# A change to a kernel

A Trainium2 kernel in raw Bass. Each change is traced through the code before it is run; then its result is given, and at the end why.

## The inputs

From the reference program:

~~~python
kernel_name = 'mk_seq_postln_d2_jaxref_r8_50f977'
~~~

The reference program's inputs, by name, type and shape:

~~~text
L0_attn_x: float32 [8, 512, 128]
L0_attn_Wq: float32 [128, 128]
L0_attn_Wm: float32 [128, 128]
L0_attn_W1: float32 [128, 256]
L0_attn_W2: float32 [256, 128]
L0_attn_g1: float32 [128]
L0_attn_b1: float32 [128]
L0_attn_g2: float32 [128]
L0_attn_b2: float32 [128]
L0_ffn_router_w: float32 [64, 128]
L0_ffn_w_gate: float32 [64, 128, 96]
L0_ffn_w_up: float32 [64, 128, 96]
L0_ffn_w_down: float32 [64, 96, 128]
L0_ffn_ws_gate_up: float32 [128, 192]
L0_ffn_ws_down: float32 [96, 128]
L1_attn_ln_w: float32 [128]
L1_attn_ln_b: float32 [128]
L1_attn_Wh: float32 [128, 512]
L1_attn_bh: float32 [512]
L1_attn_Wqk: float32 [128, 128]
L1_attn_bqk: float32 [128]
L1_attn_qk_w: float32 [4, 128]
L1_attn_qk_b: float32 [4, 128]
L1_attn_rel_table: float32 [32]
L1_attn_Wout: float32 [256, 128]
L1_attn_bout: float32 [128]
L1_ffn_Wg: float32 [8, 128]
L1_ffn_W1: float32 [8, 512, 128]
L1_ffn_b1: float32 [8, 512]
L1_ffn_Wo: float32 [128, 256]
L1_ffn_bo: float32 [128]
~~~

## The kernel

This version passes the check below. Parts that the changes do not touch are left out, as marked.

~~~python
import numpy as np
import concourse.bass as bass
from concourse import mybir
from contextlib import ExitStack
F32 = mybir.dt.float32
F32R = mybir.dt.float32r
I32 = mybir.dt.int32
U32 = mybir.dt.uint32
ALU = mybir.AluOpType
ACT = mybir.ActivationFunctionType
AX = mybir.AxisListType
P = 128
B, L, D = 8, 512, 128
T = B * L
NT = L // P
PAIRS = B // 2
EPS = 1e-5
H0, DH = 8, 16
ATTN_EPS = 1e-6
E0, K0N, F0, CAP = 64, 8, 96, 64
EP = E0 // 2
EP_EARLY = 12
ROW = D + E0
# ... lines 24 to 26 left out
G, HID, QK = 32, 256, 128
# ... lines 28 to 37 left out
def bcast_last(ap, n):
    shape = list(ap.shape) + [n]
    return ap.unsqueeze(len(shape) - 1).broadcast_to(shape)
def bcast_mid(ap, n):
    return ap.unsqueeze(1).broadcast_to([ap.shape[0], n, ap.shape[1]])
def bucket_runs():
# ... lines 44 to 53 left out
            runs[-1] = (runs[-1][0], runs[-1][1] + 1, b)
        else:
            runs.append((n, 1, b))
# ... lines 57 to 62 stand in the diff
        keep = {}
        def k(name, shape, dt=F32):
            keep[name] = sb("c_" + name, shape, dt)
# ... lines 66 to 79 left out
        self.setup_loaded = sem("c_setup_loaded")
        self.setup_skew = sem("c_setup_skew")
        self.setup_pool = sem("c_setup_pool")
        self.act_setup = sem("c_setup_act")
        self.setup_cols = sem("c_setup_cols")
        self.n_loads = 19
# ... lines 86 to 113 left out
    def setup_sync(self, sp):
# ... lines 115 to 125 left out
        assert len(loads) == self.n_loads
        for dst, src in loads:
            sp.dma_start(dst, src).then_inc(self.setup_loaded, 16)
    def setup_sync_skew(self, sp):
        k, G2 = self.k, 2 * G - 1
        sp.wait_ge(self.setup_pool, self.pool_ext)
        for j in range(G):
            sp.dma_start(self.skew[j:j + 1, :], k["ext"][0:1, 0:G2]).then_inc(self.setup_skew, 16)
        sp.wait_ge(self.setup_skew, 16 * G)
        src = bass.AP(tensor=self.skew.tensor, offset=G - 1, ap=[[G2 - 1, G], [1, G]])
        for q in range(P // G):
            sp.dma_start(k["biasT"][q * G:(q + 1) * G, q * G:(q + 1) * G], src).then_inc(self.setup_skew, 16)
    def setup_pool_early(self, pool):
        g, k = self.nc.gpsimd, self.k
        c = [0]
        def chain(ins):
            c[0] += 1
            ins.then_inc(self.setup_pool, 1)
            pool.wait_ge(self.setup_pool, c[0])
        pool.wait_ge(self.setup_loaded, 16 * self.n_loads)
        chain(g.memset(k["ext"][:, :], 0.0))
        for n0, cnt, b in bucket_runs():
            for n in range(n0, n0 + cnt):
                ins = g.tensor_scalar(k["ext"][:, G - 1 + n:G + n], k["rel"][:, b:b + 1], BIAS_SCALE, None, ALU.mult)
        chain(ins)
        self.pool_ext = c[0]
        chain(g.memset(k["biasT"][:, :], MASKED))
        self.pool_masked = c[0]
        chain(g.memset(k["ltmask"][:, :], 0.0))
        for q in range(P // G - 1):
            chain(g.memset(k["ltmask"][q * G:(q + 1) * G, (q + 1) * G:P], 1.0))
        g.memset(k["one11"][:, :], 1.0)
        g.memset(k["mhalf"][:, :], -0.5)
        g.memset(k["eps"][:, :], EPS)
        chain(g.memset(k["ones_f"][:, :], 1.0))
        g.tensor_copy(k["ones"][:, :], k["ones_f"][:, :])
        g.iota(k["iota8"][:, :], pattern=[[1, E1]], base=0, channel_multiplier=0, allow_small_or_imprecise_dtypes=True)
        chain(g.memset(k["sel_f"][:, :, :], 0.0))
        for o in (0, E1):
            chain(g.affine_select(out=k["sel_f"][:, :, :], in_=k["sel_f"][:, :, :], compare_op=ALU.not_equal, fill=1.0, base=-o,
                                  pattern=[[-1, E1], [0, P]], channel_multiplier=1))
        chain(g.tensor_copy(k["sel"][:, :, :], k["sel_f"][:, :, :]))
        g.tensor_copy(k["bout_hi"][:, :], k["bout"][:, :, :].rearrange("o j d -> o (j d)"))
        chain(g.tensor_copy(k["bo_hi"][:, :], k["bo16"][:, :]))
        g.tensor_tensor(k["bout_lo"][:, :], k["bout"][:, :, :].rearrange("o j d -> o (j d)"), k["bout_hi"][:, :].bitcast(F32), ALU.subtract)
        chain(g.tensor_tensor(k["bo_lo"][:, :], k["bo16"][:, :], k["bo_hi"][:, :].bitcast(F32), ALU.subtract))
        self.pool_consts = c[0]
        self.pool_chain = chain
        self.pool_c = c
# ... lines 175 to 194 left out
    def setup_pe(self, pe):
        t, k, bank = self.nc.tensor, self.k, self.bank
        pe.wait_ge(self.setup_loaded, 16 * self.n_loads)
        pe.wait_ge(self.setup_pool, self.pool_consts)
# ... lines 199 to 209 left out
    def setup_act(self, act):
        a, k, bank = self.nc.scalar, self.k, self.bank
        act.wait_ge(self.setup_cols, 1)
        a.copy(k["cols"][:, :], bank[3][:, 0:NROWS])
        a.copy(k["woT"][:, :, :], bank[3][:, 128:128 + 2 * D].rearrange("p (h d) -> p h d", h=2)).then_inc(self.act_setup, 1)
        act.wait_ge(self.setup_cols, 2)
        a.copy(k["vb"][:, :], bank[7][0:1, 0:HID])
        a.copy(k["bcols"][:, :], bank[3][:, 0:3]).then_inc(self.act_setup, 1)
    @staticmethod
    def bodies(eng, body):
        body(eng, 0, 1, r=0)
        body(eng, 1, 0, r=1, a=0)
        body(eng, 0, 1, r=2, a=1, f=0)
# ... lines 223 to 226 left out
        body(eng, 1, 0, r=B - 1, a=B - 2, f=B - 3, t=B - 4)
        body(eng, 0, 1, a=B - 1, f=B - 2, t=B - 3)
        body(eng, 1, 0, f=B - 1, t=B - 2)
        body(eng, 0, 1, t=B - 1)
    def sync(self, sp):
# ... lines 232 to 234 left out
        for q in range(4):
            if q >= 2:
                sp.wait_ge(s["w1_mm"], 2 * (q - 1))
            dst = b[f"g{q % 2}"][:, :, :].rearrange("p h l -> p (h l)").rearrange("p (n d) -> p n d", d=D)
            sp.dma_start(dst, self.inputs["W1e"][2 * q:2 * q + 2].rearrange("e (c p) d -> p (e c) d", p=P)).then_inc(self.w1_loaded[q % 2], 16)
        def body(sp, ur, ua, r=None, a=None, f=None, t=None):
# ... lines 241 to 252 left out
    def store_out(self, sp, f, u):
        dst = self.out_view[f] if isinstance(f, int) else self.out_view[bass.ds(f, 1)].rearrange("o p j d -> (o p) j d")
        sp.dma_start(dst, self.b[f"outb{u}"][:, :].rearrange("p (j d) -> p j d", d=D)).then_inc(self.out_stored[u], 16)
    def pool(self, pool):
        g, b, s, k = self.nc.gpsimd, self.b, self.s, self.k
        def rstd(name, n, step, at, done):
            var = b["mv_" + name][:, :].rearrange("p (j t) -> p j t", t=2)[:, :, 1]
# ... lines 260 to 269 left out
        def body(pool, ur, ua, r=None, a=None, f=None, t=None):
# ... lines 271 to 293 left out
            if r is not None:
# ... lines 295 to 297 left out
                mv = b["mv_r"][:, :].rearrange("p (j t) -> p j t", t=2)
                var = mv[:, :, 1]
# ... lines 300 to 320 left out
    def act(self, act):
        a_, b, s, k, bank = self.nc.scalar, self.b, self.s, self.k, self.bank
        cols, SIG = k["cols"], ACT.Sigmoid
        X, Y, Z = bank[5], bank[6], bank[7]
# ... lines 325 to 391 left out
    def dve(self, dve):
        v, b, s, k, bank = self.nc.vector, self.b, self.s, self.k, self.bank
        cols = k["cols"]
        X, Y, Z = bank[5], bank[6], bank[7]
# ... lines 396 to 401 left out
        def stats(name, src, n):
            st = b["st_" + name][:, :].rearrange("p (j t) -> p j t", t=6)
            mv = b["mv_" + name][:, :].rearrange("p (j t) -> p j t", t=2)
# ... lines 405 to 412 left out
        def norm(name, dst, src, rs, done):
            mv = b["mv_" + name][:, :].rearrange("p (j t) -> p j t", t=2)
# ... lines 415 to 418 left out
        def prod(a, step, src, dst, bias=None):
# ... lines 420 to 425 left out
        def half(f, kk):
            e, h = divmod(kk, 2)
            dve.wait_ge(s["sig"], 16 * f + (kk + 1))
            dve.wait_ge(s["a_mm"], 16 * f + (kk + 1))
            if h == 0 and e >= 3:
                dve.wait_ge(s["acc"], 7 * f + (e - 2))
            if h == 0 and e < 2 and not first(f):
                dve.wait_ge(s["acc"], 7 * f + (e - 1))
            col = 21 + 4 * e + h
            v.scalar_tensor_tensor(out=b[f"g{e % 2}"][:, h, :], in0=bank[2 * (kk % 2) + 1][:, :], scalar=cols[:, col:col + 1],
                                   in1=b[f"sg{kk % 2}"][:, :], op0=ALU.add, op1=ALU.mult).then_inc(s["g"], 1)
        def weigh(f, uf, e):
            dve.wait_ge(s["g"], 16 * f + (2 * e + 2))
            dve.wait_ge(s["cb_mm"], 8 * f + (e + 1))
            dst = b[f"acc{uf}"] if e == 0 else b[f"g{e % 2}"]
# ... lines 441 to 462 left out
                ins = v.tensor_tensor(b["mask"][:, :], b["zap"][:, :], b["lgs"][:, :], ALU.not_equal)
# ... lines 464 to 558 left out
    def pe(self, pe):
        t, b, s, k, bank = self.nc.tensor, self.b, self.s, self.k, self.bank
        X, Y, Z = bank[5], bank[6], bank[7]
        ident = self.ident
        def split3(dst, w_hi, w_lo, x_hi, x_lo, start=True, stop=True):
# ... lines 564 to 593 left out
        def body(pe, ur, ua, r=None, a=None, f=None, t=None):
# ... lines 595 to 598 left out
            for q in range(2 * E1):
# ... lines 600 to 618 left out
                if t_ is not None and q == AT["out"]:
                    pe.wait_ge(s["acc"], 7 * t_ + 7)
                    cb, acc = b[f"combT{ua}"], b[f"acc{ua}"]
                    for j in range(NT):
                        tok = slice(j * P, (j + 1) * P)
                        dst = Y[:, j * D:(j + 1) * D]
# ... lines 625 to 629 left out
                if a is not None:
                    if q == AT["v"]:
                        pe.wait_ge(s["prod5"], 5 * a + 2)
                        for j in (2, 3, 0, 1):
                            if j == 0 and t_ is not None:
                                pe.wait_ge(s["y4"], t_ + 1)
                            dst = (Y, Z)[j // 2][:, (j % 2) * HID:(j % 2 + 1) * HID]
# ... lines 637 to 645 left out
                    if q == AT["sim"]:
# ... lines 647 to 654 left out
                        t.matmul(Z[:, 384:512], b["lk"][:, 2 * P:3 * P], b["lq"][:, 3 * P:L], start=True, stop=True).then_inc(s["off_mm"], 1)
                    if q == AT["off"]:
                        pe.wait_ge(s["t1"], a + 1)
                        t.matmul(X[:, 0:256], b["lk"][:, P:2 * P], b["lq"][:, 2 * P:L], start=True, stop=True).then_inc(s["off_mm"], 1)
# ... lines 659 to 684 left out
                    if q == AT["lg"]:
# ... lines 686 to 690 left out
                        ins.then_inc(s["lg_mm"], 1)
        self.bodies(pe, body)
def build(nc, x_in, Wq, Wm, W1, W2, g1, b1, g2, b2, router_w, w_gate, w_up, w_down, ws_gate_up, ws_down,
          ln_w, ln_b, Wh, bh, Wqk, bqk, qk_w, qk_b, rel_table, Wout, bout, Wg, W1e, b1e, Wo, bo, out):
    ctx = ExitStack()
    with ctx:
        def scope():
            return ExitStack()
        def sb(name, shape, dt=F32, where=ctx):
            return where.enter_context(nc.sbuf_tensor(name, shape, dt))
        def sem(name):
            return ctx.enter_context(nc.semaphore(name))
        table = nc.dram_tensor("token_rows", (T + 1, ROW), F32, kind="Internal").ap()
        contrib = nc.dram_tensor("routed_rows", (NKEY, D), F32, kind="Internal").ap()
        ident = sb("ident", [P, P])
# ... lines 706 to 711 left out
        C = StageC(nc, sb, sem, None)
        AB = scope()
        x1T_all = sb("x1T_all", [P, T], where=AB)
# ... lines 715 to 718 left out
        keyT = sb("keyT", [P, T // 2], where=AB)
# ... lines 720 to 732 left out
        A = scope()
# ... lines 734 to 737 left out
        rw_sb = sb("rw_sb", [E0, D], where=A)
        rwT = sb("rwT", [P, E0], where=A)
        g1_bc = sb("g1_bc", [P, D], where=A)
        g2_bc = sb("g2_bc", [P, D], where=A)
        b12_bc = sb("b12_bc", [P, 2, D], where=A)
        headmask = sb("headmask", [P, D + H0], where=A)
        reset = sb("reset", [P, NT * E0], where=A)
# ... lines 745 to 751 stand in the diff
            for name, cols in dict(x=NT * D, xT=L, feat=NT * D, e=NT * D, featT=L, hT=2 * L, r=NT * D,
                                   lg=NT * E0, zap=NT * E0, mask=NT * E0, ex=NT * E0, incl=NT * E0,
                                   stats=12 * NT, mv=4 * NT, rstd=2 * NT, stats3=6 * NT, mv3=2 * NT, rstd3=NT,
                                   z=NT * H0, kvm=D + H0, top=NT * 8, esum=NT, q=NT * (D + 4), xw=NT * ROW).items():
                s[name] = sb(f"{name}_{u}", [P, cols], where=A)
            s["x1T"] = s["hT"][:, 0:L]
            s["msg"], s["msgT"], s["m2T"], s["a1"], s["a2"] = s["e"], s["xT"], s["featT"], s["feat"], s["e"]
# ... lines 759 to 761 left out
        wgu_l = sb("wgu_late", [P, 2 * (EP - EP_EARLY), 2, F0], where=late)
        wd_l = sb("wd_late", [F0, 2 * (EP - EP_EARLY), D], where=late)
        late.close()
        AB.close()
        C.buffers(sb)
        bank = [ctx.enter_context(nc.psum_tensor(f"bank{k}", [P, 512], F32)) for k in range(8)]
# ... lines 768 to 774 stand in the diff
        x_loaded = [sem(f"x_loaded{u}") for u in range(2)]
        xw_stored = [sem(f"xw_stored{u}") for u in range(2)]
        gathered = [sem(f"gathered{m}") for m in range(8)]
        x_view = x_in.rearrange("b (j p) d -> b p j d", p=P)
        table_view = table[0:T, :].rearrange("(b j p) r -> b p j r", j=NT, p=P)
        zero_view = contrib.rearrange("(n p f) d -> n p (f d)", p=P, f=ZCOLS // D)
        NZ = NKEY * D // (P * ZCOLS)
        def tiles(ap, w=D):
            return ap.rearrange("p (j d) -> p j d", d=w)
        base_rows = base_all[:, :, :].rearrange("p b (j d) -> p b j d", d=D)
# ... lines 785 to 826 left out
        C.bank, C.ident, C.landing, C.base_all = bank, ident, landing, base_all
        C.rows_scattered, C.y_sb = s_["rows_scattered"], s_["y_sb"]
        C.skew = nc.dram_tensor("bias_rows", (G, 2 * G - 1), F32, kind="Internal").ap()
        C.contrib_view = contrib.rearrange("(b j p k) d -> b p j (k d)", j=NT, p=P, k=K0N)
        C.out_view = out.rearrange("b (j p) d -> b p j d", p=P)
        C.inputs = dict(Wq=Wq, ln_w=ln_w, ln_b=ln_b, Wh=Wh, bh=bh, Wqk=Wqk, bqk=bqk, qk_w=qk_w, qk_b=qk_b, rel_table=rel_table,
                        Wout=Wout, bout=bout, Wg=Wg, W1e=W1e, b1e=b1e, Wo=Wo, bo=bo)
        block = ctx.enter_context(nc.Block())
        @block.gpsimd
        def _(pool):
            g = nc.gpsimd
            count = [0]
            def chain(ins):
                count[0] += 1
                ins.then_inc(s_["pool_setup"], 1)
                pool.wait_ge(s_["pool_setup"], count[0])
# ... lines 843 to 852 left out
            g.affine_select(out=hi, in_=hi, compare_op=ALU.is_ge, fill=0.0, base=DH - 1, pattern=[[DH, H0]], channel_multiplier=-1).then_inc(s_["consts_ready"], 1)
            chain(g.memset(reset[:, :], 1.0))
            chain(g.memset(tiles(reset[:, :], E0)[:, :, 0:1], 0.0))
            for u in range(2):
                g.memset(tiles(S[u]["q"][:, :], D + 4)[:, :, D:D + 4], 1.0).then_inc(s_["consts_ready"], 1)
                g.iota(keyc[u][:, :], pattern=[[-K0N * P, NT], [0, E0]], base=NKEY + 1 - K0N * L * PAIRS * u, channel_multiplier=-K0N,
                       allow_small_or_imprecise_dtypes=True).then_inc(s_["consts_ready"], 1)
            g.memset(epsc[:, :], EPS)
            g.memset(mhalf[:, :], -0.5).then_inc(s_["consts_ready"], 1)
# ... lines 862 to 900 stand in the diff
                g.tensor_tensor(shs[u], sgs[u], sus[u], ALU.mult).then_inc(s_["sh_sb"], 1)
            def base_sum(b, n, u):
                pool.wait_ge(s_["ysh_sb"], n)
                dst = base_all[:, b, :] if isinstance(b, int) else base_all[:, bass.ds(b, 1), :].rearrange("p o d -> p (o d)")
                g.tensor_tensor(dst, dst, yss[u], ALU.add).then_inc(s_["base_sb"], 1)
            for u in range(2):
                pool.wait_ge(xw_stored[u], 32 * PAIRS + 16)
# ... lines 908 to 917 left out
            pool.wait_ge(s_["x1T_kept"], B)
            pool.wait_ge(s_["base_sb"], B)
            pool.wait_ge(s_["zeros_written"], 16 * (NZ + 1))
            for m in range(EP):
                if m >= 8:
                    pool.wait_ge(gathered[m % 8], 16 * (m // 8))
                g.indirect_dma_start(rows_all[:, m * ROW:(m + 1) * ROW], None, table,
                                     bass.IndirectOffsetOnAxis(ap=tok_row[:, m:m + 1], axis=0)).then_inc(gathered[m % 8], 16)
# ... lines 926 to 932 left out
        def _(sp):
            for u in range(2):
                sp.dma_start(tiles(S[u]["x"][:, :]), x_view[PAIRS * u]).then_inc(x_loaded[u], 16)
# ... lines 936 to 940 left out
            for dst, src in smalls:
                sp.dma_start(dst, src).then_inc(s_["weights_ready"], 16)
            C.setup_sync(sp)
            sp.wait_ge(s_["zero_tile"], 1)
# ... lines 945 to 969 stand in the diff
        def _(act):
            a = nc.scalar
            act.wait_ge(s_["weights_ready"], 16 * 11)
            n = 2 * EP_EARLY
            act.dma_start(wgu_e[:, :, 0, :], w_gate[0:n].rearrange("e p f -> p e f")).then_inc(s_["early_weights"], 16)
            act.dma_start(wgu_e[:, :, 1, :], w_up[0:n].rearrange("e p f -> p e f")).then_inc(s_["early_weights"], 16)
            act.dma_start(wd_e[:, :, :], w_down[0:n].rearrange("e p f -> p e f")).then_inc(s_["early_weights"], 16)
            act.wait_ge(s_["zero_tile"], 1)
# ... lines 978 to 1029 stand in the diff
                n = KL // 2
                act.dma_start(wgu_l[:, k:k + n, 0, :], w_gate[e0:e0 + n].rearrange("e p f -> p e f")).then_inc(s_["late_weights"], 16)
                act.dma_start(wgu_l[:, k:k + n, 1, :], w_up[e0:e0 + n].rearrange("e p f -> p e f")).then_inc(s_["late_weights"], 16)
                act.dma_start(wd_l[:, k:k + n, :], w_down[e0:e0 + n].rearrange("e p f -> p e f")).then_inc(s_["late_weights"], 16)
            C.setup_act(act)
            act.wait_ge(s_["zeros_written"], 16 * (NZ + 1))
            def shared_up(n, u):
                act.wait_ge(s_["sg_mm"], n)
                a.activation(sgs[u], bank[4 * u][0:F0, :], ACT.Silu)
                a.copy(sus[u], bank[4 * u + 1][0:F0, :]).then_inc(s_["su_sb"], 1)
            def shared_down(n, u):
                act.wait_ge(s_["ysh_mm"], n)
                a.copy(yss[u], bank[4 * u + 2][:, :]).then_inc(s_["ysh_sb"], 1)
# ... lines 1043 to 1051 left out
            for m in range(EP):
                act.wait_ge(s_["xgT_mm"], m + 1)
                a.copy(xgT[m % 2][:, :], bank[m % 2][:, 0:P]).then_inc(s_["xgT_sb"], 1)
# ... lines 1055 to 1057 left out
            C.act(act)
        @block.vector
        def _(dve):
            v = nc.vector
            v.memset(landing(), 0.0).then_inc(s_["keyT_mm"], 1)
            v.memset(landing(), 0.0).then_inc(s_["keyT_sb"], 1)
# ... lines 1064 to 1090 stand in the diff
                    mv = tiles(s["mv"][:, :], 2)
                    for k in range(2):
# ... lines 1093 to 1095 left out
                    dve.wait_ge(s_["st1"], n)
                    v.memset(landing(), 0.0)
# ... lines 1098 to 1105 stand in the diff
                        for j in range(NT):
# ... lines 1107 to 1113 stand in the diff
                    dve.wait_ge(s_["xr2"], n)
                    for k, src in enumerate(("a1", "a2")):
                        for j in range(NT):
                            c = slice(j * D, (j + 1) * D)
                            ins = v.scalar_tensor_tensor(out=s["r"][:, c], in0=s[src][:, c], scalar=s["rstd"][:, NT * k + j:NT * k + j + 1],
# ... lines 1119 to 1124 stand in the diff
                        ins = v.bn_stats(st[:, j, :], s["r"][:, j * D:(j + 1) * D])
                    ins.then_inc(s_["st3"], 1)
                    dve.wait_ge(s_["st3"], n)
                    v.memset(landing(), 0.0)
# ... lines 1129 to 1135 stand in the diff
                    dve.wait_ge(xw_stored[u], 32 * i + 16)
# ... lines 1137 to 1144 stand in the diff
                    for j in range(NT):
                        ins = v.max(top[:, j, :], lg[:, j, :])
                    ins.then_inc(s_["pick_step"], 1)
                    dve.wait_ge(s_["pick_step"], 3 * n - 2)
                    v.tensor_tensor(tiles(s["ex"][:, :], E0), lg, bcast_last(top[:, :, 0], E0), ALU.subtract).then_inc(s_["d_sb"], 1)
                    for j in range(NT):
                        ins = v.match_replace(tiles(s["zap"][:, :], E0)[:, j, :], top[:, j, :], lg[:, j, :], NEG)
                    ins.then_inc(s_["pick_step"], 1)
                    dve.wait_ge(s_["pick_step"], 3 * n - 1)
# ... lines 1154 to 1161 stand in the diff
                    dve.wait_ge(s_["soft_step"], 3 * n - 2)
                    v.tensor_reduce(s["esum"][:, :], tiles(s["ex"][:, :], E0), AX.X, ALU.add).then_inc(s_["soft_step"], 1)
                    dve.wait_ge(s_["soft_step"], 3 * n - 1)
# ... lines 1165 to 1170 stand in the diff
                ins.then_inc(s_["round_done"], 1)
                dve.wait_ge(s_["round_done"], rounds[0])
            dve.wait_ge(s_["keyT_sb"], PAIRS + 1)
            for r in range(CAP // 8):
                step(v.max(cand[:, 8 * r:8 * r + 8], keyT[:, :]))
                if r < CAP // 8 - 1:
                    step(v.match_replace(keyT[:, :], cand[:, 8 * r:8 * r + 8], keyT[:, :], 0.0))
# ... lines 1178 to 1183 left out
            v.tensor_scalar(slot_key[:, :], slot_key[:, :], -1.0, float(NKEY), ALU.mult, ALU.add).then_inc(s_["slots_sb"], 1)
# ... lines 1185 to 1190 left out
            for m in range(EP):
# ... lines 1192 to 1194 left out
                v.tensor_tensor(hexp[m % 2][:, :], sil[m % 2][:, :], bank[2 + m % 2][0:F0, P:2 * P], ALU.mult).then_inc(s_["hexp_sb"], 1)
# ... lines 1196 to 1200 left out
        def _(pe):
            t = nc.tensor
            def transposes(dst, src, w=D):
                for j in range(NT):
                    ins = t.transpose(dst[:, j * P:(j + 1) * P], src[:, j * w:j * w + P], ident[:, :])
                return ins
            pe.wait_ge(s_["consts_ready"], 8)
# ... lines 1208 to 1233 stand in the diff
                        ft = s["featT"][:, j * P:(j + 1) * P]
# ... lines 1235 to 1278 stand in the diff
                xs = x1T_all[:, b * L:(b + 1) * L] if isinstance(b, int) else x1T_all[:, bass.ds(b * L, L)]
                t.matmul(bank[4 * u][0:F0, :], wsgu_sb[:, 0:F0], xs, start=True, stop=True)
# ... lines 1281 to 1286 left out
            pe.wait_ge(s_["x1T_kept"], B)
# ... lines 1288 to 1297 left out
            pe.wait_ge(s_["ysh_sb"], B)
            t.transpose(bank[6][0:CAP, 0:E0], slot_key[:, :], ident[0:E0, 0:E0]).then_inc(s_["slotT_mm"], 1)
            pe.wait_ge(s_["early_weights"], 16 * 3)
            for m in range(EP + 2):
                if m == EP_EARLY:
                    pe.wait_ge(s_["late_weights"], 16 * 12)
                if m < EP:
                    pe.wait_ge(gathered[m % 8], 16 * (m // 8 + 1))
                    t.transpose(bank[m % 2][:, 0:P], rows_all[:, m * ROW:m * ROW + D], ident[:, :]).then_inc(s_["xgT_mm"], 1)
# ... lines 1307 to 1329 left out
~~~

## The check

Each version is built for the chip and then run in the instruction-level simulator with its race detector on. The run must end, and the outputs must be finite and agree with the reference within bounds. A version can fail by a data race, a semaphore race, a deadlock, NaN or inf, wrong values, a read of memory that it has not written, or a refusal by the build. The simulator fills memory that was never written with NaN and refuses most reads of bytes that still belong to an earlier tile. The race detector takes semaphore waits and drains, with what follows from them, as order. Queue order serves between TensorE's matmuls and transposes, except in the row-tile case below; on another engine it does not order a compute instruction's write after an earlier compute instruction's read, whatever the distance. It also counts as data races, when nothing orders them, two engines on one PSUM bank and 32-partition quadrant, reads included; two matmuls from different row tiles of one tiling mode into one bank and quadrant; and two Pool instructions in which different Q7 cores both read or both write the same 16 partitions, the cores being counted from each operand's start partition. A wait on an engine's compute instruction covers its earlier compute instructions. Most reads of SBUF or PSUM bytes last written under another tensor's name are refused, padding included.

## Change 1, to the kernel above

~~~diff
--- before.py
+++ after.py
@@ -57,6 +57,14 @@
     return runs
 def first(f):
     return isinstance(f, int) and f == 0
+def stage_a(eng, half):
+    half(eng, p1=(0, 0))
+    half(eng, p1=(0, 1), p2=(0, 0))
+    with eng.Fori(0, PAIRS - 1) as i:
+        half(eng, p1=(i + 1, 0), p2=(i, 1))
+        half(eng, p1=(i + 1, 1), p2=(i + 1, 0), keys=i)
+    half(eng, p2=(PAIRS - 1, 1))
+    half(eng, keys=PAIRS - 1)
 class StageC:
     def __init__(self, nc, sb, sem, region):
         self.nc = nc
@@ -745,7 +753,7 @@
         mhalf = sb("mhalf", [P, 2 * NT], where=A)
         epsc = sb("epsc", [P, 2 * NT], where=A)
         keyc = [sb(f"keyc{u}", [P, NT * E0], where=A) for u in range(2)]
-        keys = sb("keys", [P, NT, 2, E0], where=A)
+        keys_sb = sb("keys", [P, NT, 2, E0], where=A)
         S = []
         for u in range(2):
             s = {}
@@ -768,7 +776,7 @@
         names = """consts_ready weights_ready zero_tile zeros_written xT_mm xT_sb q_mm negq eq feat_sb featT_mm kv_mm featT_sb kvm_sb
         num_mm z_step msg_sb msgT_mm msgT_sb m2T_mm m2T_sb hT_mm hT1_sb mlp_mm st1 mv1 var_eps rstd1
         xr1 xr2 centred r_step st3 mv3 rstd3 x1_sb x1T_mm x1T_sb x1T_kept lg_mm lg_sb pick_step soft_step
-        d_sb ex_sb w_sb incl_sb ka_sb key_sb keyT_mm keyT_sb rwT_mm rwT_sb pool_setup late_weights early_weights
+        d_sb ex_sb w_sb incl_sb ka_sb key_sb keyc_sb keyT_mm keyT_sb rwT_mm rwT_sb pool_setup late_weights early_weights
         round_done slots_sb slotT_mm slot_index sg_mm su_sb sh_sb ysh_mm ysh_sb base_sb
         xgT_mm xgT_sb gu_mm sil_sb hexp_sb y_mm y_sb rows_scattered""".split()
         s_ = {n: sem(n) for n in names}
@@ -862,39 +870,43 @@
             pool.wait_ge(s_["weights_ready"], 16 * 11)
             g.tensor_tensor(b12_bc[:, 0, :], b12_bc[:, 0, :], b12_bc[:, 1, :], ALU.add).then_inc(s_["consts_ready"], 1)
             pool.wait_ge(s_["consts_ready"], 8)
-            C.setup_pool_early(pool)
-            with pool.Fori(0, PAIRS) as i:
-                for u in range(2):
+            def half(pool, p1=None, p2=None, keys=None):
+                if p2:
+                    i, u = p2
+                    s, n = S[u], 2 * i + (u + 1)
+                    pool.wait_ge(s_["mv1"], n)
+                    var = tiles(s["mv"][:, :], 2)[:, :, 1]
+                    g.tensor_tensor(s["rstd"][:, :], var, epsc[:, :], ALU.add).then_inc(s_["var_eps"], 1)
+                    pool.wait_ge(s_["var_eps"], 2 * n - 1)
+                    g.tensor_tensor(s["rstd"][:, :], s["rstd"][:, :], mhalf[:, :], ALU.pow).then_inc(s_["rstd1"], 1)
+                    pool.wait_ge(s_["mv3"], n)
+                    var = tiles(s["mv3"][:, :], 2)[:, :, 1]
+                    g.tensor_tensor(s["rstd3"][:, :], var, epsc[:, 0:NT], ALU.add).then_inc(s_["var_eps"], 1)
+                    pool.wait_ge(s_["var_eps"], 2 * n)
+                    g.tensor_tensor(s["rstd3"][:, :], s["rstd3"][:, :], mhalf[:, 0:NT], ALU.pow).then_inc(s_["rstd3"], 1)
+                if p1:
+                    i, u = p1
                     s, n = S[u], 2 * i + (u + 1)
                     pool.wait_ge(x_loaded[u], 16 * i + 16)
                     g.tensor_tensor(s["r"][:, :], s["x"][:, :], s["x"][:, :], ALU.add).then_inc(s_["xr1"], 1)
                     pool.wait_ge(s_["xr1"], n)
                     g.tensor_tensor(tiles(s["r"][:, :]), tiles(s["r"][:, :]), bcast_mid(b12_bc[:, 0, :], NT), ALU.add).then_inc(s_["xr2"], 1)
-                for u in range(2):
-                    s, n = S[u], 2 * i + (u + 1)
-                    pool.wait_ge(s_["mv1"], n)
-                    var = tiles(s["mv"][:, :], 2)[:, :, 1]
-                    g.tensor_tensor(s["rstd"][:, :], var, epsc[:, :], ALU.add).then_inc(s_["var_eps"], 1)
-                    pool.wait_ge(s_["var_eps"], 4 * i + (u + 1))
-                    g.tensor_tensor(s["rstd"][:, :], s["rstd"][:, :], mhalf[:, :], ALU.pow).then_inc(s_["rstd1"], 1)
-                for u in range(2):
-                    s, n = S[u], 2 * i + (u + 1)
-                    pool.wait_ge(s_["mv3"], n)
-                    var = tiles(s["mv3"][:, :], 2)[:, :, 1]
-                    g.tensor_tensor(s["rstd3"][:, :], var, epsc[:, 0:NT], ALU.add).then_inc(s_["var_eps"], 1)
-                    pool.wait_ge(s_["var_eps"], 4 * i + (u + 3))
-                    g.tensor_tensor(s["rstd3"][:, :], s["rstd3"][:, :], mhalf[:, 0:NT], ALU.pow).then_inc(s_["rstd3"], 1)
-                for u in range(2):
+                if p2:
+                    i, u = p2
                     s, n = S[u], 2 * i + (u + 1)
                     pool.wait_ge(s_["x1T_sb"], n)
-                    g.tensor_copy(x1T_all[:, bass.ds(i * L + u * (T // 2), L)], S[u]["x1T"]).then_inc(s_["x1T_kept"], 1)
+                    seq = i + PAIRS * u
+                    kept = x1T_all[:, seq * L:(seq + 1) * L] if isinstance(i, int) else x1T_all[:, bass.ds(i * L + u * (T // 2), L)]
+                    g.tensor_copy(kept, s["x1T"]).then_inc(s_["x1T_kept"], 1)
                     pool.wait_ge(s_["incl_sb"], n)
                     g.tensor_tensor(s["incl"][:, :], keyc[u][:, :], s["incl"][:, :], ALU.subtract).then_inc(s_["ka_sb"], 1)
-                    g.tensor_scalar(keyc[u][:, :], keyc[u][:, :], float(-K0N * L), None, ALU.add)
                     pool.wait_ge(s_["ka_sb"], n)
                     pool.wait_ge(s_["keyT_mm"], i + 1)
-                    g.tensor_tensor(keys[:, :, u, :], tiles(s["incl"][:, :], E0), tiles(s["mask"][:, :], E0), ALU.mult).then_inc(s_["key_sb"], 1)
-                    pool.wait_ge(s_["key_sb"], n)
+                    g.tensor_tensor(keys_sb[:, :, u, :], tiles(s["incl"][:, :], E0), tiles(s["mask"][:, :], E0), ALU.mult).then_inc(s_["key_sb"], 1)
+                    g.tensor_scalar(keyc[u][:, :], keyc[u][:, :], float(-K0N * L), None, ALU.add).then_inc(s_["keyc_sb"], 1)
+                    pool.wait_ge(s_["keyc_sb"], n)
+            stage_a(pool, half)
+            C.setup_pool_early(pool)
             C.setup_pool_late(pool)
             def shared_product(n, u):
                 pool.wait_ge(s_["su_sb"], n)
@@ -945,25 +957,25 @@
             sp.dma_start(table[T:T + 1, :], zeros[0:1, 0:ROW]).then_inc(s_["zeros_written"], 16)
             for k in range(2 * (PAIRS - 1), NZ):
                 sp.dma_start(zero_view[k], zeros).then_inc(s_["zeros_written"], 16)
+            def load_next(i, u):
+                sp.wait_ge(s_["xT_mm"], 2 * i + u + 1)
+                sp.wait_ge(s_["xr1"], 2 * i + u + 1)
+                sp.dma_start(tiles(S[u]["x"][:, :]), x_view[bass.ds(i + (PAIRS * u + 1), 1)].rearrange("o p j d -> (o p) j d")).then_inc(x_loaded[u], 16)
+            def store(i, u, at):
+                xw = tiles(S[u]["xw"][:, :], ROW)
+                sp.wait_ge(s_["x1_sb"], 2 * i + u + 1)
+                sp.wait_ge(s_["w_sb"], 2 * i + u + 1)
+                sp.dma_start(table_view[at].rearrange("o p j d -> (o p) j d"), xw).then_inc(xw_stored[u], 16)
+                sp.dma_start(base_rows[:, at].rearrange("p o j d -> p (o j) d"), xw[:, :, 0:D]).then_inc(xw_stored[u], 16)
             with sp.Fori(0, PAIRS - 1) as i:
-                for u in range(2):
-                    sp.wait_ge(s_["xT_mm"], 2 * i + u + 1)
-                    sp.wait_ge(s_["xr1"], 2 * i + u + 1)
-                    sp.dma_start(tiles(S[u]["x"][:, :]), x_view[bass.ds(i + (PAIRS * u + 1), 1)].rearrange("o p j d -> (o p) j d")).then_inc(x_loaded[u], 16)
+                load_next(i, 0)
                 for k in range(2):
                     sp.dma_start(zero_view[bass.ds(2 * i + k, 1)].rearrange("o p f -> (o p) f"), zeros).then_inc(s_["zeros_written"], 16)
-                for u in range(2):
-                    sp.wait_ge(s_["x1_sb"], 2 * i + u + 1)
-                    sp.wait_ge(s_["w_sb"], 2 * i + u + 1)
-                    xw = tiles(S[u]["xw"][:, :], ROW)
-                    sp.dma_start(table_view[bass.ds(i + PAIRS * u, 1)].rearrange("o p j d -> (o p) j d"), xw).then_inc(xw_stored[u], 16)
-                    sp.dma_start(base_rows[:, bass.ds(i + PAIRS * u, 1)].rearrange("p o j d -> p (o j) d"), xw[:, :, 0:D]).then_inc(xw_stored[u], 16)
-            for u in range(2):
-                sp.wait_ge(s_["x1_sb"], 2 * (PAIRS - 1) + u + 1)
-                sp.wait_ge(s_["w_sb"], 2 * (PAIRS - 1) + u + 1)
-                xw = tiles(S[u]["xw"][:, :], ROW)
-                sp.dma_start(table_view[PAIRS - 1 + PAIRS * u], xw).then_inc(xw_stored[u], 16)
-                sp.dma_start(base_rows[:, PAIRS - 1 + PAIRS * u], xw[:, :, 0:D]).then_inc(xw_stored[u], 16)
+                load_next(i, 1)
+                store(i, 0, bass.ds(i, 1))
+                store(i, 1, bass.ds(i + PAIRS, 1))
+            store(PAIRS - 1, 0, slice(PAIRS - 1, PAIRS))
+            store(PAIRS - 1, 1, slice(2 * PAIRS - 1, 2 * PAIRS))
             C.setup_sync_skew(sp)
             C.sync(sp)
         @block.scalar
@@ -978,52 +990,49 @@
             act.wait_ge(s_["rwT_mm"], 1)
             a.copy(rwT[:, :], bank[2][:, 0:E0]).then_inc(s_["rwT_sb"], 1)
             act.wait_ge(s_["consts_ready"], 8)
-            with act.Fori(0, PAIRS) as i:
-                for u in range(2):
-                    n = 2 * i + (u + 1)
+            def half(act, p1=None, p2=None, keys=None):
+                if p1:
+                    i, u = p1
+                    s, n = S[u], 2 * i + (u + 1)
                     act.wait_ge(s_["xT_mm"], n)
-                    a.copy(S[u]["xT"][:, :], bank[4 * u][:, :]).then_inc(s_["xT_sb"], 1)
-                for u in range(2):
-                    s, n = S[u], 2 * i + (u + 1)
+                    a.copy(s["xT"][:, :], bank[4 * u][:, :]).then_inc(s_["xT_sb"], 1)
                     act.wait_ge(s_["q_mm"], n)
                     a.activation(s["e"][:, :], bank[4 * u + 1][:, :], ACT.Relu, scale=-1.0).then_inc(s_["negq"], 1)
                     a.copy(tiles(s["q"][:, :], D + 4)[:, :, 0:D], tiles(bank[4 * u + 1][:, :]))
                     act.wait_ge(s_["negq"], n)
                     a.activation(s["e"][:, :], s["e"][:, :], ACT.Exp, scale=-1.0).then_inc(s_["eq"], 1)
-                for u in range(2):
-                    s, n = S[u], 2 * i + (u + 1)
+                if keys is not None:
+                    act.wait_ge(s_["keyT_mm"], keys + 2)
+                    dst = keyT[:, keys * L:(keys + 1) * L] if isinstance(keys, int) else keyT[:, bass.ds(keys * L, L)]
+                    a.copy(dst, bank[3][:, :]).then_inc(s_["keyT_sb"], 1)
+                if p1:
                     act.wait_ge(s_["featT_mm"], n)
                     a.copy(s["featT"][:, :], bank[4 * u][:, :]).then_inc(s_["featT_sb"], 1)
-                for u in range(2):
-                    s, n = S[u], 2 * i + (u + 1)
                     act.wait_ge(s_["msgT_mm"], n)
                     a.copy(s["msgT"][:, :], bank[4 * u][:, :]).then_inc(s_["msgT_sb"], 1)
-                for u in range(2):
-                    s, n = S[u], 2 * i + (u + 1)
+                if p2:
+                    v, m = p2[1], 2 * p2[0] + (p2[1] + 1)
+                    act.wait_ge(s_["x1T_mm"], m)
+                    a.copy(S[v]["x1T"], bank[4 * v][:, :]).then_inc(s_["x1T_sb"], 1)
+                if p1:
                     act.wait_ge(s_["m2T_mm"], n)
                     a.copy(s["m2T"][:, :], bank[4 * u + 2][:, :]).then_inc(s_["m2T_sb"], 1)
-                for u in range(2):
-                    s, n = S[u], 2 * i + (u + 1)
+                if p2:
+                    act.wait_ge(s_["lg_mm"], m)
+                    a.copy(S[v]["lg"][:, :], bank[4 * v + 1][:, 0:NT * E0]).then_inc(s_["lg_sb"], 1)
+                if p1:
                     act.wait_ge(s_["hT_mm"], n)
+                    if not first(i):
+                        act.wait_ge(s_["x1T_kept"], n - 2)
                     a.activation(s["hT"][:, 0:L], bank[4 * u][:, :], ACT.Relu)
                     a.activation(s["hT"][:, L:2 * L], bank[4 * u + 3][:, :], ACT.Relu).then_inc(s_["hT1_sb"], 1)
-                for u in range(2):
-                    n = 2 * i + (u + 1)
-                    act.wait_ge(s_["x1T_mm"], n)
-                    a.copy(S[u]["x1T"], bank[4 * u][:, :]).then_inc(s_["x1T_sb"], 1)
-                for u in range(2):
-                    s, n = S[u], 2 * i + (u + 1)
-                    act.wait_ge(s_["lg_mm"], n)
-                    a.copy(s["lg"][:, :], bank[4 * u + 1][:, 0:NT * E0]).then_inc(s_["lg_sb"], 1)
-                for u in range(2):
-                    s, n = S[u], 2 * i + (u + 1)
-                    act.wait_ge(s_["d_sb"], n)
-                    a.activation(s["ex"][:, :], s["ex"][:, :], ACT.Exp).then_inc(s_["ex_sb"], 1)
-                act.wait_ge(s_["keyT_mm"], i + 2)
-                a.copy(keyT[:, bass.ds(i * L, L)], bank[3][:, :]).then_inc(s_["keyT_sb"], 1)
+                if p2:
+                    act.wait_ge(s_["d_sb"], m)
+                    a.activation(S[v]["ex"][:, :], S[v]["ex"][:, :], ACT.Exp).then_inc(s_["ex_sb"], 1)
+            stage_a(act, half)
             for u in range(2):
                 act.wait_ge(xw_stored[u], 32 * PAIRS + 16)
-            act.wait_ge(s_["key_sb"], B)
+            act.wait_ge(s_["keyc_sb"], B)
             KL = EP - EP_EARLY
             for k in range(0, 2 * KL, KL // 2):
                 e0 = 2 * EP_EARLY + k
@@ -1064,27 +1073,9 @@
             for u in range(2):
                 v.memset(landing(), 0.0).then_inc(xw_stored[u], 16)
             dve.wait_ge(s_["consts_ready"], 8)
-            with dve.Fori(0, PAIRS) as i:
-                for u in range(2):
-                    s, n = S[u], 2 * i + (u + 1)
-                    dve.wait_ge(s_["eq"], n)
-                    v.scalar_tensor_tensor(out=s["feat"][:, :], in0=bank[4 * u + 1][:, :], scalar=0.0, in1=s["e"][:, :],
-                                           op0=ALU.max, op1=ALU.add).then_inc(s_["feat_sb"], 1)
-                for u in range(2):
-                    s, n = S[u], 2 * i + (u + 1)
-                    dve.wait_ge(s_["kv_mm"], n)
-                    v.tensor_tensor(s["kvm"][:, 0:D], bank[4 * u + 2][:, 0:D], headmask[:, 0:D], ALU.mult)
-                    v.tensor_scalar(s["kvm"][:, D:D + H0], headmask[:, D:D + H0], bank[4 * u + 2][:, D:D + 1], None, ALU.mult).then_inc(s_["kvm_sb"], 1)
-                for u in range(2):
-                    s, n = S[u], 2 * i + (u + 1)
-                    dve.wait_ge(s_["num_mm"], n)
-                    v.tensor_scalar(s["z"][:, :], bank[4 * u + 2][:, 256:256 + NT * H0], ATTN_EPS, None, ALU.add).then_inc(s_["z_step"], 1)
-                    dve.wait_ge(s_["z_step"], 2 * n - 1)
-                    v.reciprocal(s["z"][:, :], s["z"][:, :]).then_inc(s_["z_step"], 1)
-                    dve.wait_ge(s_["z_step"], 2 * n)
-                    v.tensor_tensor(s["msg"][:, :].rearrange("p (a c) -> p a c", c=DH), bank[4 * u + 1][:, :].rearrange("p (a c) -> p a c", c=DH),
-                                    bcast_last(s["z"][:, :], DH), ALU.mult).then_inc(s_["msg_sb"], 1)
-                for u in range(2):
+            def half(dve, p1=None, p2=None, keys=None):
+                if p2:
+                    i, u = p2
                     s, n = S[u], 2 * i + (u + 1)
                     dve.wait_ge(s_["mlp_mm"], n)
                     st = tiles(s["stats"][:, :], 6)
@@ -1098,8 +1089,6 @@
                     for k in range(2 * NT):
                         ins = v.bn_aggr(mv[:, k, :], st[:, k, :])
                     ins.then_inc(s_["mv1"], 1)
-                for u in range(2):
-                    s, n = S[u], 2 * i + (u + 1)
                     mv = tiles(s["mv"][:, :], 2)
                     dve.wait_ge(s_["mv1"], n)
                     for k, dst, gain in ((0, "a1", g1_bc), (1, "a2", g2_bc)):
@@ -1107,7 +1096,14 @@
                             ins = v.scalar_tensor_tensor(out=s[dst][:, j * D:(j + 1) * D], in0=bank[4 * u + 1 + k][:, j * D:(j + 1) * D],
                                                          scalar=mv[:, NT * k + j, 0:1], in1=gain[:, :], op0=ALU.subtract, op1=ALU.mult)
                     ins.then_inc(s_["centred"], 1)
-                for u in range(2):
+                if p1:
+                    i, u = p1
+                    s, n = S[u], 2 * i + (u + 1)
+                    dve.wait_ge(s_["eq"], n)
+                    v.scalar_tensor_tensor(out=s["feat"][:, :], in0=bank[4 * u + 1][:, :], scalar=0.0, in1=s["e"][:, :],
+                                           op0=ALU.max, op1=ALU.add).then_inc(s_["feat_sb"], 1)
+                if p2:
+                    i, u = p2
                     s, n = S[u], 2 * i + (u + 1)
                     dve.wait_ge(s_["centred"], n)
                     dve.wait_ge(s_["rstd1"], n)
@@ -1119,6 +1115,15 @@
                                                          in1=s["r"][:, c], op0=ALU.mult, op1=ALU.add)
                         ins.then_inc(s_["r_step"], 1)
                         dve.wait_ge(s_["r_step"], 2 * n - 1 + k)
+                if p1:
+                    i, u = p1
+                    s, n = S[u], 2 * i + (u + 1)
+                    dve.wait_ge(s_["kv_mm"], n)
+                    v.tensor_tensor(s["kvm"][:, 0:D], bank[4 * u + 2][:, 0:D], headmask[:, 0:D], ALU.mult)
+                    v.tensor_scalar(s["kvm"][:, D:D + H0], headmask[:, D:D + H0], bank[4 * u + 2][:, D:D + 1], None, ALU.mult).then_inc(s_["kvm_sb"], 1)
+                if p2:
+                    i, u = p2
+                    s, n = S[u], 2 * i + (u + 1)
                     v.memset(landing(), 0.0)
                     st, mv = tiles(s["stats3"][:, :], 6), tiles(s["mv3"][:, :], 2)
                     for j in range(NT):
@@ -1129,7 +1134,18 @@
                     for j in range(NT):
                         ins = v.bn_aggr(mv[:, j, :], st[:, j, :])
                     ins.then_inc(s_["mv3"], 1)
-                for u in range(2):
+                if p1:
+                    i, u = p1
+                    s, n = S[u], 2 * i + (u + 1)
+                    dve.wait_ge(s_["num_mm"], n)
+                    v.tensor_scalar(s["z"][:, :], bank[4 * u + 2][:, 256:256 + NT * H0], ATTN_EPS, None, ALU.add).then_inc(s_["z_step"], 1)
+                    dve.wait_ge(s_["z_step"], 2 * n - 1)
+                    v.reciprocal(s["z"][:, :], s["z"][:, :]).then_inc(s_["z_step"], 1)
+                    dve.wait_ge(s_["z_step"], 2 * n)
+                    v.tensor_tensor(s["msg"][:, :].rearrange("p (a c) -> p a c", c=DH), bank[4 * u + 1][:, :].rearrange("p (a c) -> p a c", c=DH),
+                                    bcast_last(s["z"][:, :], DH), ALU.mult).then_inc(s_["msg_sb"], 1)
+                if p2:
+                    i, u = p2
                     s, n = S[u], 2 * i + (u + 1)
                     mv, xw = tiles(s["mv3"][:, :], 2), tiles(s["xw"][:, :], ROW)
                     dve.wait_ge(s_["rstd3"], n)
@@ -1137,8 +1153,6 @@
                     for j in range(NT):
                         ins = v.tensor_scalar(xw[:, j, 0:D], s["r"][:, j * D:(j + 1) * D], mv[:, j, 0:1], s["rstd3"][:, j:j + 1], ALU.subtract, ALU.mult)
                     ins.then_inc(s_["x1_sb"], 1)
-                for u in range(2):
-                    s, n = S[u], 2 * i + (u + 1)
                     dve.wait_ge(s_["lg_sb"], n)
                     v.memset(landing(), 0.0)
                     lg, top = tiles(s["lg"][:, :], E0), tiles(s["top"][:, :], 8)
@@ -1154,8 +1168,6 @@
                     v.tensor_tensor(s["mask"][:, :], s["zap"][:, :], s["lg"][:, :], ALU.not_equal).then_inc(s_["pick_step"], 1)
                     dve.wait_ge(s_["pick_step"], 3 * n)
                     v.tensor_tensor_scan(s["incl"][:, :], reset[:, :], s["mask"][:, :], 0.0, ALU.mult, ALU.add).then_inc(s_["incl_sb"], 1)
-                for u in range(2):
-                    s, n = S[u], 2 * i + (u + 1)
                     xw = tiles(s["xw"][:, :], ROW)
                     dve.wait_ge(s_["ex_sb"], n)
                     v.tensor_tensor(s["ex"][:, :], s["ex"][:, :], s["mask"][:, :], ALU.mult).then_inc(s_["soft_step"], 1)
@@ -1165,6 +1177,7 @@
                     v.reciprocal(s["esum"][:, :], s["esum"][:, :]).then_inc(s_["soft_step"], 1)
                     dve.wait_ge(s_["soft_step"], 3 * n)
                     v.tensor_tensor(xw[:, :, D:ROW], tiles(s["ex"][:, :], E0), bcast_last(s["esum"][:, :], E0), ALU.mult).then_inc(s_["w_sb"], 1)
+            stage_a(dve, half)
             rounds = [0]
             def step(ins):
                 rounds[0] += 1
@@ -1208,26 +1221,28 @@
             pe.wait_ge(s_["weights_ready"], 16 * 11)
             t.transpose(bank[2][:, 0:E0], rw_sb[:, :], ident[0:E0, 0:E0]).then_inc(s_["rwT_mm"], 1)
             pe.wait_ge(s_["rwT_sb"], 1)
-            with pe.Fori(0, PAIRS) as i:
-                for u in range(2):
+            def half(pe, p1=None, p2=None, keys=None):
+                if p1:
+                    i, u = p1
+                    s, n = S[u], 2 * i + (u + 1)
                     pe.wait_ge(x_loaded[u], 16 * i + 16)
-                    transposes(bank[4 * u], S[u]["x"]).then_inc(s_["xT_mm"], 1)
-                for u in range(2):
-                    s, n = S[u], 2 * i + (u + 1)
+                    transposes(bank[4 * u], s["x"]).then_inc(s_["xT_mm"], 1)
                     pe.wait_ge(s_["xT_sb"], n)
                     for j in range(NT):
                         ins = t.matmul(bank[4 * u + 1][:, j * D:(j + 1) * D], s["xT"][:, j * P:(j + 1) * P], Wq_sb[:, :], start=True, stop=True)
                     ins.then_inc(s_["q_mm"], 1)
-                for u in range(2):
-                    s, n = S[u], 2 * i + (u + 1)
+                if keys is not None:
+                    pe.wait_ge(s_["key_sb"], 2 * keys + 2)
+                    for j in range(NT):
+                        ins = t.transpose(bank[3][:, j * P:(j + 1) * P], keys_sb[:, j, :, :].rearrange("p u e -> p (u e)"), ident[:, :])
+                    ins.then_inc(s_["keyT_mm"], 1)
+                if p1:
                     pe.wait_ge(s_["feat_sb"], n)
                     transposes(bank[4 * u], s["feat"]).then_inc(s_["featT_mm"], 1)
                     for j in range(NT):
                         ins = t.matmul(bank[4 * u + 2][:, 0:D + 1], s["feat"][:, j * D:(j + 1) * D], s["q"][:, j * (D + 4):j * (D + 4) + D + 1],
                                        start=(j == 0), stop=(j == NT - 1))
                     ins.then_inc(s_["kv_mm"], 1)
-                for u in range(2):
-                    s, n = S[u], 2 * i + (u + 1)
                     pe.wait_ge(s_["featT_sb"], n)
                     pe.wait_ge(s_["kvm_sb"], n)
                     for j in range(NT):
@@ -1235,44 +1250,35 @@
                         t.matmul(bank[4 * u + 1][:, j * D:(j + 1) * D], ft, s["kvm"][:, 0:D], start=True, stop=True)
                         ins = t.matmul(bank[4 * u + 2][:, 256 + j * H0:256 + (j + 1) * H0], ft, s["kvm"][:, D:D + H0], start=True, stop=True)
                     ins.then_inc(s_["num_mm"], 1)
-                for u in range(2):
-                    s, n = S[u], 2 * i + (u + 1)
                     pe.wait_ge(s_["msg_sb"], n)
                     transposes(bank[4 * u], s["msg"]).then_inc(s_["msgT_mm"], 1)
-                for u in range(2):
-                    s, n = S[u], 2 * i + (u + 1)
+                if p2:
+                    v, m = p2[1], 2 * p2[0] + (p2[1] + 1)
+                    pe.wait_ge(s_["x1_sb"], m)
+                    transposes(bank[4 * v], S[v]["xw"], ROW).then_inc(s_["x1T_mm"], 1)
+                if p1:
                     pe.wait_ge(s_["msgT_sb"], n)
                     t.matmul(bank[4 * u + 2][:, :], Wm_sb[:, :], s["msgT"][:, :], start=True, stop=True).then_inc(s_["m2T_mm"], 1)
+                if p2:
+                    pe.wait_ge(s_["x1T_sb"], m)
+                    for j in range(NT):
+                        ins = t.matmul(bank[4 * v + 1][:, j * E0:(j + 1) * E0], S[v]["x1T"][:, j * P:(j + 1) * P], rwT[:, :], start=True, stop=True)
+                    ins.then_inc(s_["lg_mm"], 1)
+                if p1:
                     for j in range(NT):
                         t.matmul(bank[4 * u + 1][:, j * D:(j + 1) * D], s["msgT"][:, j * P:(j + 1) * P], Wm_sb[:, :], start=True, stop=True)
-                pe.wait_ge(s_["keyT_sb"], i + 1)
-                for u in range(2):
-                    s, n = S[u], 2 * i + (u + 1)
                     pe.wait_ge(s_["m2T_sb"], n)
+                    if u == 0 and not first(i):
+                        pe.wait_ge(s_["keyT_sb"], i)
                     t.matmul(bank[4 * u][:, :], W1_sb[:, 0:D], s["m2T"][:, :], start=True, stop=True)
                     t.matmul(bank[4 * u + 3][:, :], W1_sb[:, D:2 * D], s["m2T"][:, :], start=True, stop=True).then_inc(s_["hT_mm"], 1)
-                for u in range(2):
-                    s, n = S[u], 2 * i + (u + 1)
                     pe.wait_ge(s_["hT1_sb"], n)
                     for j in range(NT):
                         for h in range(2):
                             ins = t.matmul(bank[4 * u + 2][:, j * D:(j + 1) * D], s["hT"][:, h * L + j * P:h * L + (j + 1) * P], W2_sb[:, h, :],
                                            start=(h == 0), stop=(h == 1))
                     ins.then_inc(s_["mlp_mm"], 1)
-                for u in range(2):
-                    s, n = S[u], 2 * i + (u + 1)
-                    pe.wait_ge(s_["x1_sb"], n)
-                    transposes(bank[4 * u], s["xw"], ROW).then_inc(s_["x1T_mm"], 1)
-                for u in range(2):
-                    n = 2 * i + (u + 1)
-                    pe.wait_ge(s_["x1T_sb"], n)
-                    for j in range(NT):
-                        ins = t.matmul(bank[4 * u + 1][:, j * E0:(j + 1) * E0], S[u]["x1T"][:, j * P:(j + 1) * P], rwT[:, :], start=True, stop=True)
-                    ins.then_inc(s_["lg_mm"], 1)
-                pe.wait_ge(s_["key_sb"], 2 * i + 2)
-                for j in range(NT):
-                    ins = t.transpose(bank[3][:, j * P:(j + 1) * P], keys[:, j, :, :].rearrange("p u e -> p (u e)"), ident[:, :])
-                ins.then_inc(s_["keyT_mm"], 1)
+            stage_a(pe, half)
             pe.wait_ge(s_["keyT_sb"], PAIRS + 1)
             C.setup_pe(pe)
             def shared_up(b, u):
~~~

### Trace

1. Hunks in diff order.
   - `stage_a` is added: six `half` calls, with `Fori(0, PAIRS - 1)` around two of them (PAIRS = 4, so i = 0, 1, 2).
   - The tile `keys` becomes `keys_sb`, keeping its tensor name.
   - A semaphore `keyc_sb` is added.
   - Pool: `half` replaces the pair loop, the keyc update moves after `key_sb`, and `C.setup_pool_early` moves after the stage.
   - SP: `load_next` and `store` replace the two-u loops.
   - ACT: `half`, a new `x1T_kept` wait, and the late-weight guard changes from `key_sb` to `keyc_sb`.
   - DVE and PE: `half`, with the keys transposes moved one half later.

2. Schedule. The halves run p1(0,0); p1(0,1)+p2(0,0); p1(1,0)+p2(0,1); p1(1,1)+p2(1,0)+keys 0; and so on to p1(3,1)+p2(3,0)+keys 2; p2(3,1); keys 3. Both phases follow the order (0,0),(0,1),(1,0), so n runs 1..8 and every per-n count holds. `var_eps` has two increments per p2, so the waits 2n-1 and 2n are exact. `r_step` 2n-1+k, `z_step` 2n, and `pick_step` and `soft_step` 3n also stay sequential. In any half p1 and p2 have opposite u, so the hazards for one u lie between p2(i,u) and p1(i+1,u), one half later.

3. Pool, `r`. Does xr1 of p1(i+1,u) overwrite `r` while DVE still reads it for x1? Pool's p2(i,u) waited `x1T_sb` n, which follows PE's `x1_sb` wait. Pool reaches the next p1 only after that, so the write is ordered.

4. `e`, `feat`, `featT`, `xT` and `q` in p1(i+1,u).
   - ACT rewrites `e` (a2) after its p2 wait on `x1T_mm`, hence after DVE's r steps.
   - DVE rewrites `feat` (a1) after `dve.wait_ge(s_["r_step"], 2 * n - 1 + k)`.
   - `xT`, `q` and `featT` are rewritten behind `xT_mm`, `q_mm` and `featT_mm`. Those are PE increments issued after the old PE readers, and the Trainium skill's TensorE page says MATMULs complete in program order.

5. `hT`, whose first half is `x1T`. ACT's Relu in p1(1,0) has n = 3 and waits `x1T_kept` 1, which is Pool's copy for (0,0). For p1(3,1), n = 8 waits 6, the copy for (2,1). The PE reader is behind ACT's `lg_mm` wait. p1(0,0) and p1(0,1) skip the wait through `first`, and no copy of the same u's `x1T` exists by then. In the other direction, ACT's x1T copy waits `x1T_mm`, behind the mlp matmuls.

6. Banks 4u..4u+2.
   - x transposes into bank 4u follow `x1T_sb`, waited by PE in p2.
   - q into bank 4u+1 follows `xT_sb`, an ACT instruction later than the lg copy.
   - x1T into 4v follows `hT1_sb`, and lg into 4v+1 follows `x1_sb`, so DVE's centred reads are finished.
   - kv into 4u+2 follows the same chain.
   - num waits `kvm_sb`; ACT's q copy precedes `eq`, and so `feat_sb`. msgT waits `msg_sb`, and mlp waits `m2T_sb`.
   
   Other-u work sits in other banks.

7. Bank 3, shared by hT (u = 0) and the keys transposes. Keys i runs beside p1(i+1,1). The last bank 3 write was p1(i+1,0), whose ACT read ended at `hT1_sb`, waited by PE. The next hT write, p1(i+2,0), waits `keyT_sb` i+2. The count is 1 initially plus keys 0..i, which makes i+2. For p1(1,0) the wait is 1, and only DVE's initial memset can meet it, since keys 0 comes later on PE. Keys 3 follows everything and brings the final count to 5 = PAIRS+1.

8. `keys_sb`. Pool p2(i,u) waits `keyT_mm` i+1. At i = 0 that is the initial 1; at i = 1 it needs keys 0, which PE issues early in the same half. Keys 0 needs `key_sb` 2, from Pool's p2(0,1) in the previous half. Could this close a cycle? PE's earlier work in that half (x transposes and q) needs only ACT's xT copy and x. Pool's p2(0,1) needs only `keyT_mm` 1. No cycle forms.

9. `incl`, `mask`, `keyc`. The keyc update now follows the `ka_sb` wait, so its earlier read is complete, and `pool.wait_ge(s_["keyc_sb"], n)` covers key_sb as well. DVE rewrites `mask` and `incl` two halves later, after `rstd1` of the new n, which Pool issues past that wait.

10. Cross-engine progress within one half. DVE runs stats(p2), feat, r, kvm, stats3, msg, x1, lg picks, weights. PE runs x, q, keys, featT, kv, num, msgT, x1T(p2), m2T, lg, hT, mlp. ACT's ex comes last, needing `d_sb`; DVE then waits `ex_sb`. ACT's hT needs PE's hT, which needs m2T and no later DVE work. Pool's rstd3 needs `mv3`, which DVE reaches after kvm; the Pool work ahead of kvm, such as `rstd1`, `xr2` and `key_sb`, comes before Pool's `mv3` wait. Pool's `xr2` of p1 is used a half later. Each arrow points backward.

11. SP. `load_next(i,0)` waits `xT_mm` and `xr1` 2i+1; `load_next(i,1)` waits 2i+2 and precedes the stores. Trip 0: x(1,0) and x(1,1) are loaded before store(0,0) waits `w_sb` 1 and store(0,1) waits `w_sb` 2. The latter comes in half p1(1,0)+p2(0,1), whose x is loaded. x(2,0) follows, needed two halves later. The last loop trip loads i+1 = 3. `xw_stored` runs 16, 48, 80, 112, 144, against DVE's 32i+16 and the final 144. The closing static slices have the same rank as the `ds` ones.

12. DVE's own `ex`, `esum` and `xw` rewrites: `dve.wait_ge(xw_stored[u], 32 * i + 16)` follows SP's `w_sb` wait, so older reads are done. `z` is rewritten after `num_mm`, behind `msg_sb`.

13. Late weights overlay region A. ACT has passed `keyT_mm` 5 (PE's reads of `keys_sb`), xw_stored 144 for both u (DVE work through `w_sb`) and `keyc_sb` 8 (Pool's last write to keyc). This is stronger than the old guard, whose keyc update preceded key_sb.

14. Moved setup. SP's skew, PE's `setup_pe` and ACT's setup all come after the stage in their queues; no printed stage wait needs `setup_pool`. `pool_ext` is set in the gpsimd block, traced before SP's. `setup_pe` reuses banks after `keyT_sb` 5, an ACT instruction after all ACT bank reads.

15. Build. `half` variables are bound wherever they are used: p1 sets s, n, u, while p2 on ACT and PE uses v, m; DVE's `half` does not rebind `v`. One extra semaphore leaves the names list at 74. `landing()` is traced more often (four p2 copies instead of two); its definition is among the left-out lines and is not guessed.

16. Weighing. No printed line yields a race, cycle or stale read. The riskiest new access is ACT's Relu into `hT` while Pool may still copy `x1T`; `act.wait_ge(s_["x1T_kept"], n - 2)` closes it. Second is bank 3, closed by `pe.wait_ge(s_["keyT_sb"], i)`. What remains is the hidden capacity of `landing` and unprinted lines. The forecast is a pass.

Verdict before the run: it passes the check (chance of passing: 85 in 100).

### Result

The version failed with a data race.

~~~text
RaceCondition: Single-core race (core 0)
WRITE(c_biasT) without proper synchronization with prior op WRITE(c_biasT) which is Pool instruction #136, but this WRITE is only synchronized with Pool instructions through #135. The current op is SDMA packets on HWDGE queue of SP (qSPDynamicHW) engines 0,1,2,3,4,5,6,7,8,9,10,11,12,13,14,15 (#95 on engine 0).
Prior Instruction I-247 :  PL Memset wait:S[c_setup_pool]>=2 out=[dt.float32@c_biasT_set:[[128, 128], [1, 128]]] mode=Const constant=4048155338  update:S[c_setup_pool]++1
Current Instruction I-1198 :  SP DMACopy wait:S[c_setup_skew]>=512 out=[dt.float32@c_biasT_set:[[128, 32], [1, 32]]] in=[dt.float32@bias_rows_set+31:[[62, 32], [1, 32]]] queue=qSPDynamicHW mode=Copy oob_is_err=True cce_op=AluOpType.bypass single_packet=False ant_dge_precooked=True  update:S[c_setup_skew]+=16
~~~

## Trying a fix

The message sets SP's DMA into `biasT` against Pool instruction #136, the memset of `biasT` with MASKED; SP is ordered only through #135. In `setup_pool_early` the memset of `ext` raises `setup_pool` to 1, the last `tensor_scalar` to 2 (`pool_ext`), and the `biasT` memset, which itself waits for 2, to 3 (`pool_masked`). `setup_sync_skew` waits for `pool_ext` only; its wait for 512 = 16 * G counts the skew row stores alone. Formerly the setup preceded Pool's pair loop, so SP's `w_sb` waits followed the memset through Pool's `rstd3`. Moving `C.setup_pool_early(pool)` behind `stage_a` removed that cover, which step 14 missed. SP needs a wait for `pool_masked`; raising its existing wait supplies it and keeps the move. `setup_pe` already waits for `pool_consts`.

~~~diff
--- before.py
+++ after.py
@@ -137,5 +137,5 @@
     def setup_sync_skew(self, sp):
         k, G2 = self.k, 2 * G - 1
-        sp.wait_ge(self.setup_pool, self.pool_ext)
+        sp.wait_ge(self.setup_pool, self.pool_masked)
         for j in range(G):
             sp.dma_start(self.skew[j:j + 1, :], k["ext"][0:1, 0:G2]).then_inc(self.setup_skew, 16)
~~~

A count of 3 includes the `ext` writes and the `biasT` memset, so both the row stores and the four block DMAs follow them. `pool_masked` is set where `pool_ext` is, before SP's block is traced. Later increments are chained behind the third, so they cannot race with this wait, and Pool's memset needs nothing from SP's skew, so no cycle arises. The remaining risk is a left-out consumer of a Pool constant that relied on the early setup. Chance of passing: 88 in 100.

The patched version passed the check.

The run bears out that the wait for `pool_masked` closes the reported race and that no further fault stops the simulator; the patched version was not run on a chip. The moved setup stays. Given up is the overlap of the row stores with the `biasT` memset: they read only `ext`. A second wait, for `pool_masked`, could instead stand after `sp.wait_ge(self.setup_skew, 16 * G)`, with the wait for `pool_ext` kept ahead of the row stores, which read `ext`. "Later increments are chained" is printed for `setup_pool_early`; for `setup_pool_late`, left out, it is a guess.

## Why change 1 failed

The rule: a semaphore wait orders what it counts and what follows from that, and two queues that access the same bytes, at least one of them writing, need an order that reaches the particular instruction. Before the change that order was borrowed: SP's `x1_sb` waits led back through DVE's `rstd3` wait to Pool work queued behind the completed memset.

On a chip the missing order is real: the Trainium skill's overview calls unsynced access to the same memory a real hazard, and a memset landing last would leave the diagonal blocks masked. The 32 row DMAs completing first make that unlikely; not run.

The trace in hindsight. Step 14 went wrong. It noted that setup "all come after the stage in their queues; no printed stage wait needs `setup_pool`", asking whether the stage depended on setup, whether `pool_ext` was assigned in time and whether the banks of `setup_pe` were free. It did not ask what the moved memset had been ordered before. Nor did it check whether the waits in `setup_sync_skew` cover everything that function overwrites, though all the lines needed for that are printed.

Step 15 also miscounts: the names list holds 75 semaphores, not 74, with no effect on the verdict. Step 13's "stronger than the old guard" is wrong too, again without effect: the old wait for `key_sb` 8 already covered the `keyc` update queued before it, so the new guard covers the same work in the new order. Step 16's "No printed line yields a race, cycle or stale read" falls with step 14. The message does not touch the pipeline steps 3 to 13, and the patched version passed with those lines unchanged.

To carry over. When a block of setup moves later on an engine, list every write and read in it and find, for each conflicting access on another queue that must come later, a wait that leads back to that particular instruction; order that came only through work now queued ahead of the block is lost.
